# A change to a kernel

A Trainium2 kernel in raw Bass. Each change is traced through the code before it is run; then its result is given, and at the end why.

## The inputs

From the reference program:

~~~python
kernel_name = 'mk_adaln_d2_jaxref_r8_2cc54f'
~~~

The reference program's inputs, by name, type and shape:

~~~text
L0_attn_x: float32 [16, 256, 128]
L0_attn_Wq: float32 [128, 128]
L0_attn_Wv: float32 [128, 128]
L0_attn_Wc: float32 [128, 128]
L0_attn_Wp1: float32 [128, 128]
L0_attn_Wp2: float32 [128, 128]
L0_attn_identity: float32 [128]
L0_ffn_Wqkv: float32 [6, 128, 3072]
L0_ffn_q_scale: float32 [6, 64]
L0_ffn_k_scale: float32 [6, 64]
L0_ffn_Wo: float32 [6, 1024, 128]
L0_ffn_ln_g: float32 [6, 128]
L0_ffn_ln_b: float32 [6, 128]
L0_ffn_W1: float32 [6, 128, 682]
L0_ffn_b1: float32 [6, 682]
L0_ffn_W2: float32 [6, 341, 128]
L0_ffn_b2: float32 [6, 128]
L0_c: float32 [16, 128]
L0_wmod: float32 [128, 768]
L1_attn_wqkv: float32 [128, 144]
L1_attn_bqkv: float32 [144]
L1_attn_w_attn_out: float32 [128, 128]
L1_attn_b_attn_out: float32 [128]
L1_attn_w_in: float32 [128, 512]
L1_attn_conv_w: float32 [256, 4]
L1_attn_conv_b: float32 [256]
L1_attn_w_xproj: float32 [256, 40]
L1_attn_w_dt: float32 [8, 256]
L1_attn_b_dt: float32 [256]
L1_attn_A_log: float32 [256, 16]
L1_attn_Dp: float32 [256]
L1_attn_w_out: float32 [256, 128]
L1_ffn_router_w: float32 [128, 16]
L1_ffn_wg_r: float32 [16, 128, 32]
L1_ffn_wu_r: float32 [16, 128, 32]
L1_ffn_wd_r: float32 [16, 32, 128]
L1_ffn_wg_s: float32 [2, 128, 64]
L1_ffn_wu_s: float32 [2, 128, 64]
L1_ffn_wd_s: float32 [2, 64, 128]
L1_c: float32 [16, 128]
L1_wmod: float32 [128, 768]
~~~

## The kernel

This version passes the check below. Parts that the changes do not touch are left out, as marked.

~~~python
from contextlib import ExitStack
import numpy as np
import concourse.bass as bass
from concourse import mybir
ALU = mybir.AluOpType
ACT = mybir.ActivationFunctionType
AX = mybir.AxisListType
F32 = mybir.dt.float32
BF16 = mybir.dt.bfloat16
P = 128
B = 16
T = 256
# ... lines 13 to 17 left out
        self.nc, self.dram, self.out, self.ctx = nc, dram, out, ctx
    def sb(self, ctx, name, shape, dt=F32):
        return ctx.enter_context(self.nc.sbuf_tensor(name, shape, dt))
    def ps(self, ctx, name, shape, dt=F32):
        return ctx.enter_context(self.nc.psum_tensor(name, shape, dt))
def sems(nc, ctx, names):
    return [ctx.enter_context(nc.semaphore(n)) for n in names.split()]
def clear_released_semaphores(nc):
    ids = sorted(nc.released_uncleared_semaphores)
    nc.all_engine_barrier()
    first = ids[0]
    for this, after in zip(ids, ids[1:] + [None]):
        if after != this + 1:
            nc.gpsimd.sem_clear(range(first, this + 1))
            first = after
    nc.all_engine_barrier()
def setup_stage(k):
    nc, d = k.nc, k.dram
    with ExitStack() as ctx:
# ... lines 37 to 43 left out
        loaded, exped, siluing, silu_ready, mod_ready, gating, gate_ready = sems(
# ... lines 45 to 93 left out
def polar_schedule(low=1e-6):
    steps = []
# ... lines 96 to 104 left out
def polar_stage(k):
    nc, d = k.nc, k.dram
    steps = polar_schedule()
    with ExitStack() as ctx:
# ... lines 109 to 111 left out
        rows = k.sb(ctx, "polar_rows", [P, 2])
# ... lines 113 to 118 left out
        loaded, squared, rowed, summed, normed, scaled, gram, poly, next_x, next_t, stored = sems(
# ... lines 120 to 128 left out
        def _(act):
            act.wait_ge(summed, 1)
            nc.scalar.activation(norm[:, :], NN[:, :], ACT.Sqrt).then_inc(normed, 1)
            for n in range(len(steps)):
                act.wait_ge(next_x, n + 1)
                nc.scalar.activation(X[:, :, :], v(XN), ACT.Copy).then_inc(stored, 1)
        @block.vector
        def _(dve):
            nc.vector.memset(ones[:, :], 1.0).then_inc(squared, 1)
            dve.wait_ge(loaded, 64)
            nc.vector.tensor_tensor(sq[:, :, :], X[:, :, :], X[:, :, :], ALU.mult).then_inc(squared, 1)
            dve.wait_ge(squared, 2)
            nc.vector.tensor_reduce(rows[:, :], sq[:, :, :], AX.X, ALU.add).then_inc(rowed, 1)
# ... lines 142 to 147 left out
            last.then_inc(scaled, 1)
            for n, (a, b) in enumerate(steps):
# ... lines 150 to 159 left out
                nc.vector.tensor_copy(k.PT[:, :, :], v(TN)).then_inc(scaled, 1)
        @block.tensor
        def _(pe):
            pe.wait_ge(rowed, 1)
            nc.tensor.matmul(NN[:, :], ones[:, :], rows[:, :], start=True, stop=True).then_inc(summed, 1)
            for n in range(len(steps)):
                pe.wait_ge(scaled, n + 1)
                if n:
                    pe.wait_ge(stored, n)
# ... lines 169 to 178 left out
def rows_stage(k, which, pairs):
    nc = k.nc
    with ExitStack() as ctx:
        row_ps = k.ps(ctx, f"rows{which}_ps", [P, 2, 4, P])
        filled, copied = sems(nc, ctx, f"ro{which}_filled ro{which}_copied")
# ... lines 184 to 199 left out
def modulate_stage(k, which, xhat, scale_row, shift_row):
    nc = k.nc
    G = 4
    with ExitStack() as ctx:
        scaled, = sems(nc, ctx, f"mo{which}_scaled")
# ... lines 205 to 208 left out
        def _(dve):
            for i, g in enumerate(range(0, B, G)):
                nc.vector.tensor_tensor(h[:, g:g + G], h[:, g:g + G], wide(scale_row, g), ALU.mult).then_inc(scaled, 1)
                dve.wait_ge(scaled, i + 1)
                nc.vector.tensor_tensor(h[:, g:g + G], h[:, g:g + G], wide(shift_row, g), ALU.add)
def residual_stage(k, which, y, gate_row):
    nc = k.nc
    G = 4
    with ExitStack() as ctx:
        gated, = sems(nc, ctx, f"re{which}_gated")
# ... lines 219 to 232 left out
def norm_stage(k, which, xhat):
    nc = k.nc
    NG, G = 4, NT // 4
    with ExitStack() as ctx:
# ... lines 237 to 239 left out
        centred, squared, summed, meaned, rooted = sems(
# ... lines 241 to 254 left out
        def _(dve):
            for g in range(NG):
# ... lines 257 to 261 left out
                nc.vector.tensor_tensor(xhat[:, s, :], k.x[:, s, :], mean[:, s].unsqueeze(2).to_broadcast([P, G, P]),
                                        ALU.subtract).then_inc(centred, 1)
# ... lines 264 to 284 left out
def scan_stage(k, xhat, gate_row):
# ... lines 286 to 297 left out
    at = nup
# ... lines 299 to 307 left out
    with ExitStack() as ctx:
# ... lines 309 to 312 left out
        Wc = k.sb(ctx, "scan_WcT", [P, P])
# ... lines 314 to 327 left out
        (loaded, staged, turned, hT_ready, proj_ready, q_stored, v_stored, inited, z_ready, sq_ready, mean_ready,
         rinv_ready, combined, qv_ready, y_ready, gated, added, odds_moved, log_ready) = sems(
# ... lines 330 to 334 left out
        def _(sp):
            sp.dma_start(Wq[:, :], d["WqT"]).then_inc(loaded, 16)
            sp.dma_start(Wv[:, :], d["WvT"]).then_inc(loaded, 16)
            sp.dma_start(Wc[:, :], d["WcT"]).then_inc(loaded, 16)
            sp.dma_start(idn[:, :], d["L0_attn_identity"].rearrange("(p a) -> p a", a=1)).then_inc(loaded, 16)
# ... lines 340 to 346 left out
        def _(pe):
            for b in range(B):
# ... lines 349 to 355 left out
                pe.wait_ge(loaded, 64)
# ... lines 357 to 364 left out
            pe.wait_ge(inited, 3)
# ... lines 366 to 398 left out
        def _(act):
            nc.scalar.preload_act_table_set('natural_log_exp_and_others')
            for b in range(B):
# ... lines 402 to 407 left out
                nc.scalar.activation(vT[:, b, :], z_ps[:, b % 2, 0:T], ACT.Copy).then_inc(v_stored, 1)
# ... lines 409 to 418 left out
            act.wait_ge(inited, 3)
# ... lines 420 to 434 left out
        def _(dve):
            nc.vector.memset(avg[:, :], 1.0 / P).then_inc(inited, 1)
            nc.vector.memset(eps[:, :], 1e-8).then_inc(inited, 1)
            dve.wait_ge(loaded, 64)
            nc.vector.tensor_copy(E[:, 0, :], idn[:, 0:1].to_broadcast([P, B])).then_inc(inited, 1)
# ... lines 440 to 476 left out
DEPTH, HEADS, HD, WIN = 6, 16, 64, 32
INNER = HEADS * HD
FF = int(P * 4 * 2 / 3)
PAIRS = HEADS // 2
# ... lines 481 to 490 left out
    def __init__(self, nc, ctx, name, n=1):
        self.sem, self.n = ctx.enter_context(nc.semaphore(name)), n
    def at(self, u, j):
        return (u + 2) * self.n + j
# ... lines 495 to 498 left out
        self.I, self.k = I, k
# ... lines 500 to 528 left out
def fill_tables():
    count, first = 1, {}
# ... lines 531 to 539 left out
    count, last = start + here * (ROUNDS - 1), {}
# ... lines 541 to 560 left out
def transformer_stage(k, z):
    nc, d = k.nc, k.dram
    with ExitStack() as ctx:
        sb = lambda name, shape, dt=F32: k.sb(ctx, "tf_" + name, shape, dt)
# ... lines 565 to 613 left out
        ev = lambda name, n=1: Event(nc, ctx, "tf_" + name, n)
        consts, mults, zeroed, masks_ready, tabled, tables_saved, weights = sems(
            nc, ctx, "tf_consts tf_mults tf_zeroed tf_masks_ready tf_tabled tf_tables_saved tf_weights")
        filled, copied = sems(nc, ctx, "tf_filled tf_copied")
# ... lines 618 to 624 left out
        scored, maxed, centred, exped, den_sum, den_inv, prob_ready, o_copied, out_done, z_added = (
# ... lines 626 to 628 left out
        hidden, gelued, gated, y_done, y_added = ev("hidden", 3), ev("gelued", 3), ev("gated", 3), ev("y_done"), ev("y_added")
        block = ctx.enter_context(nc.Block())
        @block.sync
        def _(sp):
# ... lines 633 to 636 left out
            for l in range(DEPTH):
                sp.dma_start(mult[:, l, :, :], d["rope_scales"][l:l + 1, :, :].to_broadcast([P, 4, HD])).then_inc(mults, 16)
# ... lines 639 to 746 left out
        def _(pool):
# ... lines 748 to 760 left out
            def normalise(step, kind):
# ... lines 762 to 765 left out
                nc.gpsimd.tensor_tensor(v, v, rn[:, t, HEADS * kind:HEADS * (kind + 1)].unsqueeze(2)
                                        .to_broadcast([P, HEADS, HD]), ALU.mult).then_inc(normed.sem, 1)
# ... lines 768 to 794 left out
        def _(pe):
# ... lines 796 to 893 left out
            def output(step):
# ... lines 895 to 902 left out
                last.then_inc(out_done.sem, 1)
# ... lines 904 to 923 left out
            def narrow(step):
# ... lines 925 to 935 left out
                last.then_inc(y_done.sem, 1)
# ... lines 937 to 978 left out
        def _(act):
# ... lines 980 to 983 left out
            def copy_input(F, slot):
                act.wait_ge(filled, F + 1)
                nc.scalar.activation(xsT[:, slot, WIN:WIN + T], trans[:, 0, 0:T], ACT.Copy).then_inc(copied, 1)
# ... lines 987 to 1000 left out
            def copy_part(step, kind):
# ... lines 1002 to 1005 left out
                nc.scalar.activation(dst, src, ACT.Copy).then_inc(copied, 1)
# ... lines 1007 to 1011 left out
            def copy_probs(step):
                act.wait_ge(filled, place(step, "p") + 1)
                nc.scalar.activation(probT[:, step.t(3), :, :], flat2(trans).rearrange("p (a c) -> p a c", a=PAIRS),
                                     ACT.Copy).then_inc(copied, 1)
            def keep_out(step):
                act.wait_ge(pv_done.sem, pv_done.at(step.tile(3), 2))
                nc.scalar.activation(oT[:, step.t(3), :, :], flat2(mixed).rearrange("p (a c) -> p a c", a=PAIRS),
                                     ACT.Copy).then_inc(o_copied.sem, 1)
# ... lines 1020 to 1073 left out
        def _(dve):
# ... lines 1075 to 1127 left out
            def add_output(step):
                tau, t, unit = step.tile(4), step.t(4), step.unit(4)
                g, s = unit // 2, unit % 2 * 2 + t
                dve.wait_ge(out_done.sem, out_done.at(tau, 1))
# ... lines 1132 to 1154 left out
            def add_hidden(J, g):
                dve.wait_ge(y_done.sem, y_done.at(J, 1))
# ... lines 1157 to 1188 left out
QH, QD = 16, 8
QG, QS = 4, 4
# ... lines 1191 to 1203 left out
        self.I, self.k = I, k
# ... lines 1205 to 1218 left out
def mqa_stage(k, h):
# ... lines 1220 to 1222 left out
    with ExitStack() as ctx:
        sb = lambda name, shape, dt=F32: k.sb(ctx, "mq_" + name, shape, dt)
        Wq, Wk, Wv, Wout = sb("Wq", [P, QS, P]), sb("Wk", [P, P]), sb("Wv", [P, 32]), sb("Wout", [P, P])
# ... lines 1226 to 1246 left out
        ev = lambda name, n=1: Event(nc, ctx, "mq_" + name, n)
        loaded, inited, masked = sems(nc, ctx, "mq_loaded mq_inited mq_masked")
# ... lines 1249 to 1252 left out
        x_filled, qa_ready, ot_copied, back, inverted, o_ready, o_turned, oT_ready, y_done, y_added = (
            ev(n, TT) for n in "x_filled qa_ready ot_copied back inverted o_ready o_turned oT_ready y_done y_added".split())
        pv_done, kept, settled = ev("pv_done", 3), ev("kept", 4), ev("settled", 4)
        block = ctx.enter_context(nc.Block())
        @block.sync
        def _(sp):
            for e in hu_ready:
                e.start(sp)
            for dst, name in ((Wq[:, :, :], "mqa_Wq"), (Wk[:, :], "mqa_Wk"), (Wv[:, :], "mqa_Wv"),
                              (Wout[:, :], "L1_attn_w_attn_out"), (bq[:, :], "mqa_bq"), (bk[:, :], "mqa_bk"),
                              (bv[:, :], "mqa_bv"), (bout[:, :], "mqa_bout"), (mask32[:, :, :], "causal_mask")):
                sp.dma_start(dst, d[name]).then_inc(loaded, 16)
# ... lines 1265 to 1271 left out
        def _(pool):
            nc.gpsimd.memset(mx[:, :, :, :], 0.0).then_inc(inited, 1)
            nc.gpsimd.memset(ones[:, :], 1.0).then_inc(inited, 1)
            kept.start(pool)
            settled.start(pool)
            pool.wait_ge(loaded, 144)
            def keep(n, i, j):
# ... lines 1279 to 1283 left out
                nc.gpsimd.affine_select(heads, heads, pattern=[[0, 2 * QS], [1, P]], base=0, channel_multiplier=-1,
                                        compare_op=ALU.is_ge, fill=0.0).then_inc(kept.sem, 1)
# ... lines 1286 to 1293 left out
        def _(pe):
            for e in (f_filled, v_filled, scored, x_filled, e_filled, pv_done, back, o_turned, y_done):
                e.start(pe)
            pe.wait_ge(loaded, 144)
            pe.wait_ge(inited, 2)
            pe.wait_ge(masked, 2)
            def front(n, part):
# ... lines 1301 to 1306 left out
                else:
                    pe.wait_ge(f_copied.sem, f_copied.at(u, part))
# ... lines 1309 to 1358 left out
            def attend(n, lag, c):
# ... lines 1360 to 1362 left out
                else:
                    pe.wait_ge(kept.sem, kept.at(u, c + 2))
# ... lines 1365 to 1385 left out
            def output(n, t):
# ... lines 1387 to 1389 left out
                nc.tensor.matmul(back_ps[:, P:2 * P], ones[:, :], bout[:, :], start=False, stop=True).then_inc(y_done.sem, 1)
# ... lines 1391 to 1422 left out
        def _(act):
            for e in (f_copied, v_copied, exped, ot_copied, oT_ready):
                e.start(act)
            act.wait_ge(loaded, 144)
# ... lines 1427 to 1432 left out
            def front(n, part):
                u, p = n.unit(0), n.ring(0, 2)
                act.wait_ge(f_filled.sem, f_filled.at(u, part + 1))
# ... lines 1436 to 1451 left out
            def values(n):
# ... lines 1453 to 1456 left out
                nc.scalar.activation(V1[:, n.ring(1, 4), :, :], front_ps[:, 0:TT * 32].rearrange("p (t e) -> p t e", t=TT),
                                     ACT.Copy).then_inc(v_copied.sem, 1)
            def copy_product(n, lag, t):
# ... lines 1460 to 1462 left out
                nc.scalar.activation(OT[:, t, :], pv_ps[:, :], ACT.Copy).then_inc(ot_copied.sem, 1)
            def copy_out(n, lag, t):
                u = n.unit(lag)
                act.wait_ge(o_turned.sem, o_turned.at(u, t + 1))
                act.wait_ge(y_done.sem, y_done.at(u - 1, t + 1))
                nc.scalar.activation(oT[:, t, :], back_ps[:, 0:P], ACT.Copy).then_inc(oT_ready.sem, 1)
# ... lines 1469 to 1486 left out
        def _(dve):
            for e in (maxed, qa_ready, inverted, o_ready, y_added):
                e.start(dve)
            dve.wait_ge(loaded, 144)
            nc.vector.tensor_copy(mask[:, :, :], mask32[:, :, :]).then_inc(masked, 1)
            nc.vector.tensor_copy(identb[:, :], k.ident[:, :]).then_inc(masked, 1)
            dve.wait_ge(inited, 2)
# ... lines 1494 to 1506 left out
            def normalise(n, lag, t):
# ... lines 1508 to 1514 left out
                nc.vector.tensor_tensor(o[:, t, :, :, :], heads[:, :, :, 0:QD],
                                        dens.unsqueeze(3).to_broadcast([P, QS, QG, QD]), ALU.mult).then_inc(o_ready.sem, 1)
            def add_output(n, t):
                u = n.unit(3)
                dve.wait_ge(y_done.sem, y_done.at(u, t + 1))
# ... lines 1520 to 1530 left out
                        normalise(n, 3, 1)
                    if i == 2 and n.has(1):
                        shift(n, 1, 0)
                    if i == 3 and n.has(3):
                        add_output(n, 1)
                    if i == 4 and n.has(2):
                        normalise(n, 2, 0)
            all_turns(dve, body)
# ... lines 1539 to 1545 stand in the diff
    with ExitStack() as ctx:
        sb = lambda name, shape, dt=F32: k.sb(ctx, "mb_" + name, shape, dt)
        Win = sb("Win", [P, 2 * DI])
        taps = sb("taps", [P, DC, DI])
        Wc = sb("Wc", [P, DC, DI])
# ... lines 1551 to 1564 stand in the diff
        du = sb("du", [P, 2, NB, T])
        Csb = sb("Csb", [P, 2, PAIRS, 2, T])
        inp = sb("inp", [P, 4, 2, NB, T])
        state = sb("state", [P, 3, 2, NB, T])
        read = sb("read", [P, 3, 2, NB, T])
        yT = sb("yT", [P, 2, NB, T])
# ... lines 1571 to 1583 stand in the diff
        decayed, scanned, weighted, summed = (ev(n, PAIRS) for n in "decayed scanned weighted summed".split())
# ... lines 1585 to 1593 stand in the diff
                engine.wait_ge(event.sem, event.at(u, m + 1))
        @block.sync
        def _(sp):
            for e in stored + spread:
                e.start(sp)
# ... lines 1599 to 1618 stand in the diff
                nc.gpsimd.tensor_tensor(delta[:, v % 2, :, :], pos[:, :, :], soft[:, :, :], ALU.add)\
                    .then_inc(delta_ready.sem, 1)
# ... lines 1621 to 1626 stand in the diff
                    return
                if m == 0:
                    pool.wait_ge(spread[u % 2].sem, spread[u % 2].at(u // 2, 16))
                pool.wait_ge(scanned.sem, scanned.at(u, m + 1))
                wait_place(pool, summed, s, 3)
                nc.gpsimd.tensor_tensor(read[:, s % 3, :, :, :], state[:, s % 3, :, :, :],
# ... lines 1633 to 1661 stand in the diff
                                            xT[:, v % 2, DC - 1:DC - 1 + T], start=True, stop=True)
                last.then_inc(res_done.sem, 1)
# ... lines 1664 to 1670 stand in the diff
                pe.wait_ge(xd_ready.sem, xd_ready.at(v, 1))
                for b in range(NB):
                    last = nc.tensor.matmul(F1[:, b * T:(b + 1) * T], Wdt[:, b * P:(b + 1) * P], xd[0:DR, v % 2, :],
                                            start=True, stop=True)
                last.then_inc(dt_done.sem, 1)
            def spread_b(s):
                u, m = at_slot(s)
# ... lines 1678 to 1689 stand in the diff
                if u < 0:
                    return
                pe.wait_ge(weighted.sem, weighted.at(u, m + 1))
                if m == 0:
                    pe.wait_ge(yT_ready.sem, yT_ready.at(u - 1, 1))
                for j in range(2):
                    last = nc.tensor.matmul(y_ps[:, :], k.ident[:, :], read[:, s % 3, j, :, :],
                                            start=(m == 0 and j == 0), stop=False, skip_group_check=True)
                last.then_inc(summed.sem, 1)
                if m == PAIRS - 1:
                    for b in range(NB):
                        last = nc.tensor.matmul(y_ps[:, b * T:(b + 1) * T], D[:, b, :], uu[:, u % 3, b, :],
                                                start=False, stop=True, skip_group_check=True)
                    last.then_inc(y_done.sem, 1)
            def output(u):
                pe.wait_ge(yT_ready.sem, yT_ready.at(u, 1))
                pe.wait_ge(sres_ready.sem, sres_ready.at(min(u + 2, B - 1), 1))
                for t in range(TT):
                    for b in range(NB):
                        last = nc.tensor.matmul(F0[:, t * P:(t + 1) * P], yT[:, u % 2, b, t * P:(t + 1) * P],
# ... lines 1710 to 1737 stand in the diff
                act.wait_ge(res_done.sem, res_done.at(v - 2, 1))
                nc.scalar.activation(xT[:, v % 2, DC - 1:DC - 1 + T], F0[:, 0:T], ACT.Copy).then_inc(x_ready.sem, 1)
            def silus(v):
                act.wait_ge(conved.sem, conved.at(v, 1))
                act.wait_ge(y_done.sem, y_done.at(v - 3, 1))
                act.wait_ge(du_ready.sem, du_ready.at(v - 3, 1))
                for b in range(NB):
                    last = nc.scalar.activation(uu[:, v % 3, b, :], F1[:, b * T:(b + 1) * T], ACT.Silu,
                                                bias=conv_b[:, b:b + 1])
                last.then_inc(u_ready.sem, 1)
                act.wait_ge(res_done.sem, res_done.at(v, 1))
                act.wait_ge(yT_ready.sem, yT_ready.at(v - 3, 1))
                nc.scalar.activation(sres[:, v % 3, :, :], F0.rearrange("p (b t) -> p b t", b=NB), ACT.Silu)\
                    .then_inc(sres_ready.sem, 1)
                nc.scalar.preload_act_table_set('natural_log_exp_and_others')
            def copy_small(v):
# ... lines 1754 to 1760 stand in the diff
                for b in range(NB):
                    nc.scalar.activation(pos[:, b, :], F1[:, b * T:(b + 1) * T], ACT.Relu, bias=b_dt[:, b:b + 1])
                for b in range(NB):
                    last = nc.scalar.activation(soft[:, b, :], F1[:, b * T:(b + 1) * T], ACT.Abs, bias=b_dt[:, b:b + 1])
                last.then_inc(dt_taken.sem, 1)
                act.wait_ge(dt_taken.sem, dt_taken.at(v, 1))
                nc.scalar.activation(soft[:, :, :], soft[:, :, :], ACT.Exp, scale=-1.0).then_inc(grown.sem, 1)
            def soften(v):
                act.wait_ge(grown.sem, grown.at(v, 1))
                nc.scalar.activation(soft[:, :, :], soft[:, :, :], ACT.Ln, bias=1.0).then_inc(soft_ready.sem, 1)
            def decays(s):
# ... lines 1772 to 1774 left out
                if s == 0:
                    act.wait_ge(a_ready, 2)
                if m == 0:
                    act.wait_ge(delta_ready.sem, delta_ready.at(u, 1))
                wait_place(act, scanned, s, 2)
                for j in range(2):
                    for b in range(NB):
                        last = nc.scalar.activation(decay[:, s % 2, j, b, 1:T], delta[:, u % 2, b, 1:T], ACT.Exp,
# ... lines 1783 to 1800 stand in the diff
            for e in (inp_ready, scanned, yT_ready, out_added):
# ... lines 1802 to 1807 stand in the diff
                nc.vector.tensor_scalar(D[:, b, :], k.ident[:, :], Dp[:, b:b + 1], None, ALU.mult).then_inc(scaled, 1)
            dve.wait_ge(a_ready, 1)
            nc.vector.tensor_scalar(A[:, :, :], A[:, :, :], -1.0, None, ALU.mult).then_inc(a_ready, 1)
            def put_in(s):
                u, m = at_slot(s)
                if u < 0:
                    return
                if m == 0:
                    dve.wait_ge(du_ready.sem, du_ready.at(u, 1))
                dve.wait_ge(B_done.sem, B_done.at(u, m + 1))
                wait_place(dve, scanned, s, 4)
                nc.vector.tensor_tensor(inp[:, s % 4, :, :, :], du[:, u % 2, :, :].unsqueeze(1).to_broadcast([P, 2, NB, T]),
                                        Bps.rearrange("p (j t) -> p j t", j=2).unsqueeze(2)
                                        .to_broadcast([P, 2, NB, T]), ALU.mult).then_inc(inp_ready.sem, 1)
            def scan(s):
# ... lines 1823 to 1826 left out
                dve.wait_ge(decayed.sem, decayed.at(u, m + 1))
                wait_place(dve, weighted, s, 3)
# ... lines 1829 to 1831 left out
            def gate(u):
                dve.wait_ge(y_done.sem, y_done.at(u, 1))
                dve.wait_ge(out_done.sem, out_done.at(u - 2, 1))
                nc.vector.tensor_tensor(yT[:, u % 2, :, :], y_ps.rearrange("p (b t) -> p b t", b=NB), sres[:, u % 3, :, :],
                                        ALU.mult).then_inc(yT_ready.sem, 1)
            def add_output(u):
                dve.wait_ge(out_done.sem, out_done.at(u, 1))
                tiles = h[:, u * TT:(u + 1) * TT, :]
                nc.vector.tensor_tensor(tiles, tiles, F0[:, 0:TT * P].rearrange("p (t c) -> p t c", t=TT), ALU.add)\
                    .then_inc(out_added.sem, 1)
# ... lines 1842 to 1851 left out
def moe_stage(k, h, gate_row):
    nc, d = k.nc, k.dram
    NR = NE * MR
    with ExitStack() as ctx:
        sb = lambda name, shape, dt=F32: k.sb(ctx, "me_" + name, shape, dt)
# ... lines 1857 to 1871 left out
        one = sb("one", [P, 2, NE])
# ... lines 1873 to 1878 left out
        ev = lambda name, n=TT: Event(nc, ctx, "me_" + name, n)
        loaded, = sems(nc, ctx, "me_loaded")
# ... lines 1881 to 1889 left out
        def _(sp):
            for e in hu_ready:
                e.start(sp)
            for dst, name in ((Wg[:, :], "moe_Wg"), (Wu[:, :], "moe_Wu"), (Wsh[:, :], "moe_Wsh"),
                              (Wd[:, :, :], "moe_Wd"), (iota[:, :], "expert_numbers")):
                sp.dma_start(dst, d[name]).then_inc(loaded, 16)
# ... lines 1896 to 1902 left out
        def _(pe):
            for e in (turned, routed, up_done, hid_turned, y_done):
                e.start(pe)
            pe.wait_ge(loaded, 80)
# ... lines 1907 to 1924 left out
            def down(u, t):
                pe.wait_ge(scaled.sem, scaled.at(u, t + 1))
# ... lines 1927 to 1934 left out
                last.then_inc(y_done.sem, 1)
# ... lines 1936 to 1946 left out
        def _(act):
            for e in (hT_ready, exped, silued, hid_copied):
                e.start(act)
            def copy_turned(u, p):
                act.wait_ge(turned.sem, turned.at(u, 1))
                act.wait_ge(up_done.sem, up_done.at(u - 2, TT))
                nc.scalar.activation(hT[:, p, :], tr_ps[:, 0:T], ACT.Copy).then_inc(hT_ready.sem, 1)
# ... lines 1954 to 1961 left out
            def copy_hidden(u, t):
                act.wait_ge(hid_turned.sem, hid_turned.at(u, t + 1))
                nc.scalar.activation(hidT[:, t, 0:4, :], t_ps.rearrange("p (a c) -> p a c", a=4), ACT.Copy)
                nc.scalar.activation(hidT[:, t, 4, :], y_ps[:, P:2 * P], ACT.Copy).then_inc(hid_copied.sem, 1)
# ... lines 1966 to 1977 left out
        def _(dve):
# ... lines 1979 to 1981 left out
            dve.wait_ge(loaded, 80)
            def route(u, t):
# ... lines 1984 to 2003 left out
                nc.vector.tensor_scalar(weight[:, t, :], top[:, t, 0:2], wsum[:, t:t + 1], None, ALU.mult)\
                    .then_inc(weighted.sem, 1)
                dve.wait_ge(weighted.sem, weighted.at(u, t + 1))
# ... lines 2007 to 2013 left out
            def gate_hidden(u, t):
# ... lines 2015 to 2022 left out
                nc.vector.tensor_tensor(x, x, comb[:, t, :].unsqueeze(2).to_broadcast([P, NE, MR]), ALU.mult)\
                    .then_inc(scaled.sem, 1)
            def residual(u, t):
                dve.wait_ge(y_done.sem, y_done.at(u, t + 1))
                row = gate_row[:, u, :] if isinstance(u, int) else \
                    gate_row[:, bass.ds(u, 1), :].rearrange("p a c -> p (a c)")
                nc.vector.tensor_tensor(gy[:, t, :], y_ps[:, 0:P], row, ALU.mult).then_inc(gated.sem, 1)
# ... lines 2030 to 2039 left out
def store_stage(k):
    nc = k.nc
    with ExitStack() as ctx:
        stored, = sems(nc, ctx, "st_stored")
        block = ctx.enter_context(nc.Block())
        @block.sync
        def _(sp):
            sp.dma_start(k.out.rearrange("b (t p) d -> p (b t) d", p=P), k.x[:, :, :]).then_inc(stored, 16)
            sp.wait_ge(stored, 16)
def build(nc, dram, out):
    with ExitStack() as ctx:
# ... lines 2051 to 2079 left out
        with ExitStack() as third:
# ... lines 2081 to 2090 left out
            with ExitStack() as rows:
                gate_row = k.sb(rows, "gate_row2", [P, B, P])
# ... lines 2093 to 2095 left out
        with ExitStack() as fourth:
            y = k.sb(fourth, "y3", [P, NT, P])
            gate_row = k.sb(fourth, "gate_row3", [P, B, P])
            with ExitStack() as rows:
                scale_row = k.sb(rows, "scale_row3", [P, B, P])
                shift_row = k.sb(rows, "shift_row3", [P, B, P])
# ... lines 2102 to 2107 left out
def shape_constants():
    f = np.float32
    half = np.arange(0, HD, 2, dtype=f)
    inv_freq = f(1.0) / np.power(f(10000.0), half / f(HD))
    tok = np.arange(T, dtype=f)
    freqs = tok[:, None] * inv_freq[None, :]
    base_scale = (half + f(0.4 * HD)) / f(1.4 * HD)
    scale = np.power(base_scale[None, :], ((tok - f(T // 2)) / f(WIN // 2))[:, None])
    cos, sin = np.cos(freqs), np.sin(freqs)
    both = lambda x, y: np.concatenate([x, y], axis=1)
    inv = f(1.0) / scale
    rope = np.stack([both(cos * scale, cos * scale), both(-sin * scale, sin * scale),
                     both(cos * inv, cos * inv), both(-sin * inv, sin * inv)])
    rope = rope.reshape(4, TT, P, HD).transpose(2, 0, 1, 3).astype(f)
    i = np.arange(P)[:, None] % WIN
    j = np.arange(2 * WIN)[None, :]
    open_ = (j - WIN <= i) & (i <= j)
    first = open_ & ((np.arange(P)[:, None] >= WIN) | (j >= WIN))
    local = np.stack([np.where(first, 0, MASKED), np.where(open_, 0, MASKED)], axis=1).astype(f)
# ... lines 2127 to 2133 stand in the diff
def kernel(**inputs):
    import concourse.bacc as _bacc
    from concourse.bass_utils import run_bass_kernel_spmd as _run
    nc = _bacc.Bacc("TRN2", target_bir_lowering=False, num_devices=1)
    a = {name: np.asarray(value) for name, value in inputs.items()}
    arrays = {}
    arrays["L0_attn_x"] = a["L0_attn_x"]
    arrays["cT"] = np.stack([a["L0_c"].T, a["L1_c"].T], axis=1)
# ... lines 2142 to 2151 left out
    arrays["Wqkv_split"] = np.concatenate([qkv[:, :, :2 * INNER], v_columns], axis=2)
    arrays["W2_b2"] = np.pad(np.concatenate([a["L0_ffn_W2"], a["L0_ffn_b2"][:, None, :]], axis=1),
                             ((0, 0), (0, 3 * P - FF - 1), (0, 0)))
    sides = np.pad(a["L0_ffn_b1"].reshape(DEPTH, 2, FF), ((0, 0), (0, 0), (0, 3 * P - FF)))
    arrays["ff_b1"] = sides.reshape(DEPTH, 6, P).transpose(0, 2, 1)
    arrays["ln_gb"] = np.stack([a["L0_ffn_ln_g"].T, a["L0_ffn_ln_b"].T], axis=2)
    qs, ks = a["L0_ffn_q_scale"], a["L0_ffn_k_scale"]
    arrays["rope_scales"] = np.stack([qs, np.roll(qs, HD // 2, axis=1), ks, np.roll(ks, HD // 2, axis=1)], axis=1)
    w, bias = a["L1_attn_wqkv"], a["L1_attn_bqkv"]
    group = lambda v: np.pad(v.reshape(-1, QS, QG, QD), ((0, 0), (0, 0), (0, 0), (0, 32 - QD))).reshape(-1, QS, P)
    rows = lambda v: np.tile(np.pad(v, ((0, 0), (0, 32 - QD))), (1, QG))
    one = (np.arange(32) == QD).astype(np.float32)
    arrays.update(mqa_Wq=group(w[:, :P]), mqa_Wk=rows(w[:, P:P + QD]), mqa_Wv=np.pad(w[:, P + QD:], ((0, 0), (0, 32 - QD))),
                  mqa_bq=group(bias[None, :P])[0].T, mqa_bk=(rows(bias[None, P:P + QD])[0] + np.tile(one, QG))[:, None],
                  mqa_bv=np.pad(bias[None, P + QD:], ((0, 0), (0, 32 - QD))) + one,
                  mqa_bout=a["L1_attn_b_attn_out"][None, :], L1_attn_w_attn_out=a["L1_attn_w_attn_out"])
    blocks = lambda v: v.reshape(NB, P, -1).transpose(1, 0, 2)
# ... lines 2169 to 2175 stand in the diff
                  moe_Wsh=np.concatenate([wide(a["L1_ffn_wg_s"]), wide(a["L1_ffn_wu_s"]), a["L1_ffn_router_w"]], axis=1),
                  moe_Wd=down.reshape(HB, P, P).transpose(1, 0, 2))
    arrays.update(shape_constants())
    arrays = {"in_" + n: np.ascontiguousarray(v) for n, v in arrays.items()}
    dram = {n[3:]: nc.dram_tensor(n, v.shape, mybir.dt.from_np(v.dtype), kind="ExternalInput").ap()
            for n, v in arrays.items()}
    out = nc.dram_tensor("out_x", (B, T, P), F32, kind="ExternalOutput").ap()
    build(nc, dram, out)
    result = _run(nc, [arrays], core_ids=[0])
    return result.results[0]["out_x"]
~~~

## The check

Each version is built for the chip and then run in the instruction-level simulator with its race detector on. The run must end, and the outputs must be finite and agree with the reference within bounds. A version can fail by a data race, a semaphore race, a deadlock, NaN or inf, wrong values, a read of memory that it has not written, or a refusal by the build. The simulator fills memory that was never written with NaN and refuses most reads of bytes that still belong to an earlier tile. The race detector takes semaphore waits and drains, with what follows from them, as order. Queue order serves between TensorE's matmuls and transposes, except in the row-tile case below; on another engine it does not order a compute instruction's write after an earlier compute instruction's read, whatever the distance. It also counts as data races, when nothing orders them, two engines on one PSUM bank and 32-partition quadrant, reads included; two matmuls from different row tiles of one tiling mode into one bank and quadrant; and two Pool instructions in which different Q7 cores both read or both write the same 16 partitions, the cores being counted from each operand's start partition. A wait on an engine's compute instruction covers its earlier compute instructions. Most reads of SBUF or PSUM bytes last written under another tensor's name are refused, padding included.

## Change 1, to the kernel above

~~~diff
--- before.py
+++ after.py
@@ -1539,7 +1539,8 @@
 DI, DS, DC, DR = 2 * P, 16, 4, P // 16
 NB = DI // P
 PAIRS = DS // 2
-FRONT = PAIRS + 2
+FRONT = PAIRS + 3
+B_ROW, C_ROW, SMALL = 32, 64, 80
 def mamba_stage(k, h):
     nc, d = k.nc, k.dram
     SLOTS = range(-FRONT, B * PAIRS + 5)
@@ -1551,14 +1552,16 @@
         conv_b, b_dt, Dp = sb("conv_b", [P, NB]), sb("b_dt", [P, NB]), sb("Dp", [P, NB])
         D = sb("D", [P, NB, P])
         A = sb("A", [P, NB, DS])
-        Wx = sb("Wx", [P, NB, DR + 2 * DS])
+        Wx = sb("Wx", [P, NB, SMALL])
         Wdt = sb("Wdt", [DR, DI])
         Wout = sb("Wout", [P, NB, P])
-        sel = sb("sel", [DR + 2 * DS, DS])
+        sel32, sel = sb("sel32", [P, DS]), sb("sel", [P, DS], BF16)
         xT = sb("xT", [P, 2, DC - 1 + T])
         uu = sb("u", [P, 3, NB, T])
         sres = sb("sres", [P, 3, NB, T])
-        xd = sb("xd", [DR + 2 * DS, 2, T])
+        xd = sb("xd", [SMALL, 2, T])
+        split = sb("split", [P, 2, T], BF16)
+        left, mid = sb("left", [B_ROW + DS, T]), sb("mid", [B_ROW + DS, T], BF16)
         pos = sb("pos", [P, NB, T])
         soft = sb("soft", [P, NB, T])
         delta = sb("delta", [P, 2, NB, T])
@@ -1571,13 +1574,15 @@
         psum = k.ps(ctx, "mb_psum", [P, 8, 512])
         decay = psum[:, 0:4].rearrange("p (r j) (b t) -> p r j b t", r=2, b=NB)
         Bps, y_ps, F0, F1 = (psum[:, i] for i in range(4, 8))
-        kept = nc.dram_tensor("mb_kept", [2, 2 * DS, T], F32, kind="Internal").ap()
+        kept = nc.dram_tensor("mb_kept", [2, DS, T], F32, kind="Internal").ap()
         ev = lambda name, n=1: Event(nc, ctx, "mb_" + name, n)
-        loaded, scaled, a_ready, inited = sems(nc, ctx, "mb_loaded mb_scaled mb_a_ready mb_inited")
+        loaded, scaled, a_ready, inited, sel_ready = sems(nc, ctx, "mb_loaded mb_scaled mb_a_ready mb_inited mb_sel_ready")
         (turned, x_ready, conved, u_ready, res_done, sres_ready, small_done, xd_ready, dt_done, dt_taken, absolute, grown,
-         soft_ready, delta_ready, du_ready, y_done, yT_ready, out_done, out_added) = (ev(n) for n in (
+         soft_ready, delta_ready, du_ready, y_done, yT_ready, out_done, out_added, left_ready, mid_ready, mid_kept,
+         split_ready) = (ev(n) for n in (
              "turned x_ready conved u_ready res_done sres_ready small_done xd_ready dt_done dt_taken absolute grown "
-             "soft_ready delta_ready du_ready y_done yT_ready out_done out_added").split())
+             "soft_ready delta_ready du_ready y_done yT_ready out_done out_added left_ready mid_ready mid_kept "
+             "split_ready").split())
         stored = [ev("stored0", 16), ev("stored1", 16)]
         spread = [ev("spread0", 16), ev("spread1", 16)]
         B_done, inp_ready = ev("B_done", PAIRS), ev("inp_ready", PAIRS)
@@ -1585,9 +1590,9 @@
         block = ctx.enter_context(nc.Block())
         def at_slot(s):
             return (s // PAIRS, s % PAIRS) if 0 <= s < B * PAIRS else (-1, 0)
-        def front_at(s):
-            v, part = (s + FRONT) // PAIRS, (s + FRONT) % PAIRS
-            return (v if v < B else -1), part
+        def fronts_at(s):
+            first = (s + FRONT) // PAIRS
+            return [(v, s + FRONT - PAIRS * v) for v in (first - 1, first) if 0 <= v < B]
         def wait_place(engine, event, s, ring):
             u, m = at_slot(s - ring)
             if u >= 0:
@@ -1599,20 +1604,21 @@
             for dst, src in ((Win[:, :], d["L1_attn_w_in"]), (taps[:, :, :], d["mb_conv_rows"].to_broadcast([P, DC, DI])),
                              (conv_b[:, :], d["mb_conv_b"]), (b_dt[:, :], d["mb_b_dt"]), (Dp[:, :], d["mb_Dp"]),
                              (A[:, :, :], d["mb_A_log"]), (Wx[:, :, :], d["mb_Wx"]), (Wdt[:, :], d["L1_attn_w_dt"]),
-                             (Wout[:, :, :], d["mb_Wout"]), (sel[:, :], d["select"])):
+                             (Wout[:, :, :], d["mb_Wout"]), (sel32[:, :], d["select"])):
                 sp.dma_start(dst, src).then_inc(loaded, 16)
             for u in range(B):
                 p = u % 2
                 sp.wait_ge(xd_ready.sem, xd_ready.at(u, 1))
-                sp.dma_start(kept[p], xd[DR:DR + 2 * DS, p, :]).then_inc(stored[p].sem, 16)
+                sp.dma_start(kept[p], xd[C_ROW:C_ROW + DS, p, :]).then_inc(stored[p].sem, 16)
                 sp.wait_ge(stored[p].sem, stored[p].at(u // 2, 16))
                 sp.wait_ge(weighted.sem, weighted.at(u - 2, PAIRS))
-                sp.dma_start(Csb[:, p, :, :, :], kept[p:p + 1, DS:2 * DS, :].rearrange("o (m j) t -> o m j t", j=2)
+                sp.dma_start(Csb[:, p, :, :, :], kept[p:p + 1, :, :].rearrange("o (m j) t -> o m j t", j=2)
                              .to_broadcast([P, PAIRS, 2, T])).then_inc(spread[p].sem, 16)
         @block.gpsimd
         def _(pool):
-            for e in (delta_ready, du_ready, weighted):
+            for e in (delta_ready, du_ready, weighted, left_ready, split_ready):
                 e.start(pool)
+            nc.gpsimd.memset(split[:, :, :], 0.0).then_inc(inited, 1)
             nc.gpsimd.memset(xT[:, :, 0:DC - 1], 0.0).then_inc(inited, 1)
             def steps(v):
                 pool.wait_ge(soft_ready.sem, soft_ready.at(v, 1))
@@ -1621,6 +1627,16 @@
                 pool.wait_ge(delta_ready.sem, delta_ready.at(v, 1))
                 nc.gpsimd.tensor_tensor(du[:, v % 2, :, :], delta[:, v % 2, :, :], uu[:, v % 3, :, :], ALU.mult)\
                     .then_inc(du_ready.sem, 1)
+            def split_b(v):
+                rows = slice(B_ROW, B_ROW + DS)
+                pool.wait_ge(xd_ready.sem, xd_ready.at(v, 1))
+                nc.gpsimd.tensor_tensor(left[rows, :], xd[rows, v % 2, :], split[rows, v % 2, :], ALU.subtract)\
+                    .then_inc(left_ready.sem, 1)
+            def split_low(v):
+                rows = slice(B_ROW, B_ROW + DS)
+                pool.wait_ge(mid_ready.sem, mid_ready.at(v, 1))
+                nc.gpsimd.tensor_tensor(split[96:96 + DS, v % 2, :], left[rows, :], mid[rows, :], ALU.subtract)\
+                    .then_inc(split_ready.sem, 1)
             def weight(s):
                 u, m = at_slot(s)
                 if u < 0:
@@ -1633,29 +1649,36 @@
                                         Csb[:, u % 2, m, :, :].unsqueeze(2).to_broadcast([P, 2, NB, T]), ALU.mult)\
                     .then_inc(weighted.sem, 1)
             for s in SLOTS:
-                v, part = front_at(s)
                 weight(s - 1)
-                if part == 6 and v >= 0:
-                    steps(v)
+                for v, part in fronts_at(s):
+                    if part == 6:
+                        split_b(v)
+                    if part == 7:
+                        split_low(v)
+                    if part == 8:
+                        steps(v)
         @block.tensor
         def _(pe):
             for e in (turned, conved, res_done, small_done, dt_done, out_done, B_done, y_done, summed):
                 e.start(pe)
             pe.wait_ge(loaded, 160)
             pe.wait_ge(scaled, 1 + NB)
+            pe.wait_ge(sel_ready, 1)
+            pe.wait_ge(inited, 3)
             def turn(v):
                 pe.wait_ge(out_added.sem, out_added.at(v - 3, 1))
                 for t in range(TT):
                     last = nc.tensor.transpose(F0[:, t * P:(t + 1) * P], h[:, v * TT + t, :], k.ident[:, :])
                 last.then_inc(turned.sem, 1)
-            def convolve(v):
-                pe.wait_ge(x_ready.sem, x_ready.at(v, 1))
-                pe.wait_ge(dt_taken.sem, dt_taken.at(v - 1, 1))
-                for b in range(NB):
-                    for tap in range(DC):
-                        last = nc.tensor.matmul(F1[:, b * T:(b + 1) * T], Wc[:, tap, b * P:(b + 1) * P],
-                                                xT[:, v % 2, tap:tap + T], start=(tap == 0), stop=(tap == DC - 1))
-                last.then_inc(conved.sem, 1)
+            def convolve(v, b):
+                if b == 0:
+                    pe.wait_ge(x_ready.sem, x_ready.at(v, 1))
+                    pe.wait_ge(dt_taken.sem, dt_taken.at(v - 1, 1))
+                for tap in range(DC):
+                    last = nc.tensor.matmul(F1[:, b * T:(b + 1) * T], Wc[:, tap, b * P:(b + 1) * P],
+                                            xT[:, v % 2, tap:tap + T], start=(tap == 0), stop=(tap == DC - 1))
+                if b == NB - 1:
+                    last.then_inc(conved.sem, 1)
             def gate_in(v):
                 for b in range(NB):
                     last = nc.tensor.matmul(F0[:, b * T:(b + 1) * T], Win[:, DI + b * P:DI + (b + 1) * P],
@@ -1664,7 +1687,7 @@
             def narrow(v):
                 pe.wait_ge(u_ready.sem, u_ready.at(v, 1))
                 for b in range(NB):
-                    last = nc.tensor.matmul(F1[0:DR + 2 * DS, 0:T], Wx[:, b, :], uu[:, v % 3, b, :],
+                    last = nc.tensor.matmul(F1[0:SMALL, 0:T], Wx[:, b, :], uu[:, v % 3, b, :],
                                             start=(b == 0), stop=(b == NB - 1))
                 last.then_inc(small_done.sem, 1)
             def widen(v):
@@ -1678,12 +1701,13 @@
                 if u < 0:
                     return
                 if m == 0:
-                    pe.wait_ge(xd_ready.sem, xd_ready.at(u, 1))
+                    pe.wait_ge(split_ready.sem, split_ready.at(u, 1))
+                    pe.wait_ge(mid_kept.sem, mid_kept.at(u, 1))
                 pe.wait_ge(inp_ready.sem, inp_ready.at(u, m))
                 for j in range(2):
                     n = 2 * m + j
-                    last = nc.tensor.matmul(Bps[:, j * T:(j + 1) * T], sel[:, n:n + 1].to_broadcast([DR + 2 * DS, P]),
-                                            xd[:, u % 2, :], start=True, stop=True)
+                    last = nc.tensor.matmul(Bps[:, j * T:(j + 1) * T], sel[:, n:n + 1].to_broadcast([P, P]),
+                                            split[:, u % 2, :], start=True, stop=True)
                 last.then_inc(B_done.sem, 1)
             def add_states(s):
                 u, m = at_slot(s)
@@ -1710,28 +1734,29 @@
                                                 Wout[:, b, :], start=(b == 0), stop=(b == NB - 1))
                 last.then_inc(out_done.sem, 1)
             for s in SLOTS:
-                v, part = front_at(s)
                 add_states(s - 2)
                 spread_b(s + 2)
-                if v >= 0:
+                for v, part in fronts_at(s):
                     if part == 0:
                         turn(v)
-                    if part == 1:
-                        convolve(v)
+                    if part in (1, 2):
+                        convolve(v, part - 1)
+                    if part == 3:
                         gate_in(v)
-                    if part == 3:
+                    if part == 5:
                         narrow(v)
-                    if part == 4:
+                    if part == 6:
                         widen(v)
-                if s >= PAIRS and s % PAIRS == 3:
+                if s >= PAIRS and s % PAIRS == 2:
                     output(s // PAIRS - 1)
         @block.scalar
         def _(act):
-            for e in (x_ready, u_ready, sres_ready, xd_ready, dt_taken, absolute, grown, soft_ready, decayed):
+            for e in (x_ready, u_ready, sres_ready, xd_ready, dt_taken, absolute, grown, soft_ready, decayed, mid_ready,
+                      mid_kept):
                 e.start(act)
             nc.scalar.preload_act_table_set('natural_log_exp_and_others')
             act.wait_ge(loaded, 160)
-            act.wait_ge(inited, 2)
+            act.wait_ge(inited, 3)
             nc.scalar.activation(A[:, :, :], A[:, :, :], ACT.Exp).then_inc(a_ready, 1)
             def copy_x(v):
                 act.wait_ge(turned.sem, turned.at(v, 1))
@@ -1754,7 +1779,17 @@
                 act.wait_ge(small_done.sem, small_done.at(v, 1))
                 act.wait_ge(stored[v % 2].sem, stored[v % 2].at(v // 2 - 1, 16))
                 act.wait_ge(B_done.sem, B_done.at(v - 2, PAIRS))
-                nc.scalar.activation(xd[:, v % 2, :], F1[0:DR + 2 * DS, 0:T], ACT.Copy).then_inc(xd_ready.sem, 1)
+                act.wait_ge(left_ready.sem, left_ready.at(v - 2, 1))
+                rows = slice(B_ROW, B_ROW + DS)
+                nc.scalar.activation(split[rows, v % 2, :], F1[rows, 0:T], ACT.Copy)
+                nc.scalar.activation(xd[:, v % 2, :], F1[0:SMALL, 0:T], ACT.Copy).then_inc(xd_ready.sem, 1)
+            def split_mid(v):
+                rows = slice(B_ROW, B_ROW + DS)
+                act.wait_ge(left_ready.sem, left_ready.at(v, 1))
+                act.wait_ge(split_ready.sem, split_ready.at(v - 1, 1))
+                nc.scalar.activation(mid[rows, :], left[rows, :], ACT.Copy).then_inc(mid_ready.sem, 1)
+                act.wait_ge(mid_ready.sem, mid_ready.at(v, 1))
+                nc.scalar.activation(split[64:64 + DS, v % 2, :], mid[rows, :], ACT.Copy).then_inc(mid_kept.sem, 1)
             def bend(v):
                 act.wait_ge(dt_done.sem, dt_done.at(v, 1))
                 act.wait_ge(delta_ready.sem, delta_ready.at(v - 1, 1))
@@ -1783,18 +1818,18 @@
                                                     scale=A[:, b, 2 * m + j:2 * m + j + 1])
                 last.then_inc(decayed.sem, 1)
             for s in SLOTS:
-                v, part = front_at(s)
                 decays(s + 2)
-                if v >= 0:
+                for v, part in fronts_at(s):
                     if part == 0:
                         copy_x(v)
-                    if part == 2:
+                    if part == 4:
                         silus(v)
-                    if part == 3:
+                    if part == 5:
                         copy_small(v)
-                    if part == 4:
+                    if part == 6:
                         bend(v)
-                    if part == 5:
+                        split_mid(v)
+                    if part == 7:
                         soften(v)
         @block.vector
         def _(dve):
@@ -1802,6 +1837,7 @@
                 e.start(dve)
             nc.vector.memset(decay[:, :, :, :, 0:1], 0.0).then_inc(inited, 1)
             dve.wait_ge(loaded, 160)
+            nc.vector.tensor_copy(sel[:, :], sel32[:, :]).then_inc(sel_ready, 1)
             nc.vector.tensor_tensor(Wc[:, :, :], Win[:, 0:DI].unsqueeze(1).to_broadcast([P, DC, DI]), taps[:, :, :], ALU.mult)\
                 .then_inc(scaled, 1)
             for b in range(NB):
@@ -2127,7 +2163,9 @@
     even = (np.arange(P) // WIN % 2 == 0)[:, None, None]
     local = np.where(even, np.roll(local, WIN, axis=2), local)
     causal = np.where(np.arange(P)[None, :] <= np.arange(P)[:, None], 0, MASKED).astype(f)
-    select = np.eye(DR + 2 * DS, dtype=f)[:, DR:DR + DS]
+    select = np.zeros((P, DS), f)
+    for row in (32, 64, 96):
+        select[row:row + DS] = np.eye(DS, dtype=f)
     numbers = np.tile(np.arange(NE, dtype=f), (P, 1))
     return {"ident": np.eye(P, dtype=f), "rope": rope, "local_mask": local, "causal_mask": causal[:, None, :],
             "select": select, "expert_numbers": numbers}
@@ -2169,7 +2207,8 @@
     arrays.update(L1_attn_w_in=a["L1_attn_w_in"], mb_conv_rows=a["L1_attn_conv_w"].T.reshape(1, DC, DI),
                   mb_conv_b=blocks(a["L1_attn_conv_b"])[:, :, 0], mb_b_dt=blocks(a["L1_attn_b_dt"])[:, :, 0],
                   mb_Dp=blocks(a["L1_attn_Dp"])[:, :, 0], mb_A_log=blocks(a["L1_attn_A_log"]),
-                  mb_Wx=blocks(a["L1_attn_w_xproj"]), L1_attn_w_dt=a["L1_attn_w_dt"], mb_Wout=blocks(a["L1_attn_w_out"]))
+                  mb_Wx=np.concatenate([np.pad(part, ((0, 0), (0, 0), (0, rest))) for part, rest in zip(
+                      np.split(blocks(a["L1_attn_w_xproj"]), [DR, DR + DS], axis=2), (B_ROW - DR, B_ROW - DS, 0))], axis=2), L1_attn_w_dt=a["L1_attn_w_dt"], mb_Wout=blocks(a["L1_attn_w_out"]))
     wide = lambda v: v.transpose(1, 0, 2).reshape(P, -1)
     down = np.concatenate([a["L1_ffn_wd_r"].reshape(-1, P), a["L1_ffn_wd_s"].reshape(-1, P)])
     arrays.update(moe_Wg=wide(a["L1_ffn_wg_r"]), moe_Wu=wide(a["L1_ffn_wu_r"]),
~~~

### Trace

1. The hunks, in order.
- Constants: `FRONT` goes 10 → 11; `B_ROW, C_ROW, SMALL = 32, 64, 80`.
- Buffers: `Wx` [128,2,80], `xd` [80,2,256], `sel32` fp32, `sel` bf16 [128,16], `split` bf16 [128,2,256], `left` fp32 and `mid` bf16 [48,256].
- `kept` becomes [2,16,256]. New are the semaphore `sel_ready` and the events `left_ready`, `mid_ready`, `mid_kept`, `split_ready`.
- `fronts_at(s)` gives two units, with parts 0..15.
- SP: loads `sel32`, stores `xd[64:80]`, spreads all of `kept[p]`.
- Pool: memset of `split` (`inited` total 3), `split_b` at part 6, `split_low` at 7, `steps` at 8.
- PE: new opening waits; `convolve` by block at parts 1 and 2, `gate_in` 3, `narrow` 5, `widen` 6; `spread_b` reads `split`; `output` at `s % 8 == 2`.
- ACT: `copy_small` also writes `split[32:48]`; new `split_mid`; parts moved.
- DVE: `sel32` → `sel`. Host: `select` and the padded `mb_Wx`.

2. Slots. Unit v, part p runs at s = 8v − 11 + p. `turn` is at 8v−11, `convolve` at 8v−10 and 8v−9, `gate_in` at 8v−8, `silus` at 8v−7, `narrow` and `copy_small` at 8v−6. `widen`, `bend`, `split_mid` and `split_b` are at 8v−5, `split_low` and `soften` at 8v−4, `steps` at 8v−3. `spread_b` and `decays` of (v, m=0) are issued at 8v−2. `output(u)` is at 8u+10, which for u=15 is 130, inside `range(-11, 133)`. With `at(u, j) = (u+2)*n + j` each event starts at 2n; the body of `start` is left out.

3. Counts. SP still issues ten loads, 160. `inited` gets two Pool memsets and one DVE memset. Both waits ask for 3, the full total, so no mixture of increments meets them early. `sel_ready` has one increment and one wait for 1. The four new events are each started and incremented by one engine, once per unit.

4. Layout and values. `w_xproj` splits into 8, 16 and 16 columns, padded by 24, 16 and 0: 32+32+16 = 80. So dt sits at rows 0:8, B at 32:48 and C at 64:80, matching `xd[0:DR]`, `rows` and `xd[C_ROW:C_ROW + DS]`. `split` holds hi at 32:48, mid at 64:80 and low at 96:112. `select` has an identity at rows 32, 64 and 96, so column n sums hi+mid+low of B row n. All other rows are zero from the memset, under the name `split`, which PE awaits through `inited`. Three bf16 pieces carry about 24 bits, enough for an fp32 value. `narrow` writes all of `F1[0:80, 0:256]`, so `xd` is filled.

5. Bank F0, writers in PE order: `turn(v)` 8v−11, `gate_in(v)` 8v−8, `output(v−2)` 8v−6, `turn(v+1)` 8v−3.
- `turn(v+1)` waits `out_added.at(v-2, 1)`, the DVE read after `output(v−2)`. For v+1 = 1 the value is `at(-2,1)` = 1, already met. Is `silus(0)`'s read of F0 then covered? `widen(0)` precedes it on PE and waited `xd_ready(0)`, a later ACT instruction. It is covered.
- `gate_in(v)` follows `convolve(v, 0)`, which waited `x_ready(v)`, the copy out of F0.
- `output(u)` waits `sres_ready.at(min(u + 2, B - 1), 1)`; `silus(u+2)` is at 8u+9, one slot before. It needs `res_done(u+2)` from slot 8u+8, earlier on PE, so no cycle forms. `yT_ready(u)` needs `y_done(u)` from `add_states(8u+7)`, issued at 8u+9.
- `turn(v)` at 8v−11 needs `output(v−3)` at 8v−14, which lies before it. The DVE loop placing `gate` and `add_output` is left out.

6. Bank F1. `convolve(v,0)` waits `dt_taken(v−1)`. `narrow` waits `u_ready(v)`. `widen` waits `xd_ready(v)`, which is attached to the second copy in `copy_small` and so covers the first read of `F1[rows]` too. `conved` still rises once per unit, on b=1.

7. `split[32:48, v%2]`, written by ACT. Earlier readers are PE `spread_b(v−2)`, closed by `B_done.at(v - 2, PAIRS)`, and Pool `split_b(v−2)`, closed by the new `left_ready.at(v - 2, 1)`. The memset is closed by `act.wait_ge(inited, 3)`. `split[64:80]` is written later on ACT, after the same `B_done` wait. Its reader waits `mid_kept`.

8. `mid`. `split_mid(v)` writes it after `split_ready.at(v - 1, 1)`, the Pool read. The ACT read of `mid` by unit v−1 increments `mid_kept`; is it ordered before the rewrite? `left_ready(v)` follows `xd_ready(v)`, an ACT instruction issued after that read. Pool waited on it and ACT waits on Pool, which closes the chain.

9. `left[32:48]`. `split_b(v)` overwrites it. The ACT read of v−1 is covered by `xd_ready(v)`. The Pool read in `split_low(v−1)` needs more than queue order. Pool in `steps(v−1)` does `pool.wait_ge(delta_ready.sem, delta_ready.at(v, 1))` on its own later instruction at 8v−11, which covers `split_low(v−1)` at 8v−12 and precedes `split_b(v)` at 8v−5. That wait closes it.

10. `split[96:112, v%2]` by `split_low(v)`. `mid_ready(v)` comes after ACT's `B_done(v−2)` wait and its `left_ready(v)` wait, so both the PE read and the `left` write are ordered. For v=0, is the memset, written by core 6 when counted from partition 0, ordered before this write by core 0? `xd_ready(0)` follows ACT's `inited` 3, so yes.

11. Different Q7 cores on the same partitions. `split_b` reads `split[32:48]` and `xd[32:48]`; no other Pool instruction reads them. `left` is always addressed from partition 32, so the core is the same. `steps` and `weight` touch other tensors, from partition 0, where partitions 32:48 belong to core 2, while `split_b` reaches them with core 0. If the rule goes by partitions rather than bytes, `weight(s−1)` just before `split_b` is unordered with it: `weight` at slot 8v−5 increments `weighted`, and `split_b` waits only `xd_ready(v)`, which does not follow from it. The check's wording says "the same 16 partitions" and does not settle whether different tensors count. This suspicion stays open from v=1 on. For v=0 no `weight` precedes, and the `xT` memset is covered by `inited`.

12. Operands. Both SBUF inputs start at partition 32 in each Pool subtraction, which satisfies the equal-start rule in the Trainium skill, "VectorE: DVE Perf Modes". The output of `split_low` starts at 96 with inputs at 32, and the ACT copy goes 32 → 64. The Trainium skill, "GPSIMD Engine Reference", ties a core to its own 16 partitions for ordinary compute, yet gives cores 2 and 6 reach to both 32–47 and 96–111. It states no build refusal, so legality is plausible and not proven. No Pool operand is in PSUM. The matmul is bf16 by bf16 with K=128 into fp32 PSUM.

13. Cycles. `split_mid(0)` needs `split_b(0)`, which needs `copy_small(0)`, one slot earlier. `copy_small(v)` at 8v−6 needs `B_done(v−2, 8)`, issued at 8v−11. `decays(8v)` at 8v−2 needs `steps(v)` at 8v−3, which needs `soften(v)` at 8v−4. On Pool, `weight(8v−6)` before `split_b(v)` needs `decays(8v−6)` from slot 8v−8 and the C spread of v−1, both earlier. `silus(v)` needs `y_done(v−3)`, from 8v−15. Every edge points backwards. `steps(v)` rewrites `du[v%2]` after `weight` waited on scans of unit v−1, which cover DVE's reads of v−2.

14. Weighing. Values, counts and byte-level orders close. SBUF grows by about 3 KiB per partition; the total cannot be formed. Two doubts remain possible: the Q7 rule of step 11, if applied across tensors, and a refusal of the partition shift of step 12. Neither is certain from the printed lines. The riskiest new access is the rewrite of `left` in `split_b`, closed by the `delta_ready` wait in `steps`. The forecast is a pass, with a data race report as the likeliest alternative.

Verdict before the run: it passes the check (chance of passing: 62 in 100).

### Result

The version failed with a data race.

~~~text
RaceCondition: Serialization hazard (Pool instruction with Q7 core 0 reading SBUF partitions 32-47 then Pool instruction with Q7 core 2 reading SBUF partitions 32-47): the earlier instruction is Pool instruction #1221 and engine Pool is only synchronized with Pool instructions through #1220 when the current instruction issues; two Q7 cores both reading, or both writing, the same 16 SBUF partitions at the same time can corrupt data and hang the Pool engine (seen on trn2 hardware). Make the Pool engine wait for the earlier instruction's completion before it issues the current one.
Earlier instruction:
I-16863 :  PL TensorTensor wait:S[mb_mid_ready]>=3 out=[dt.bfloat16@mb_split_set+49152:[[512, 16], [1, 256]]] in=[dt.float32@mb_left_set+8192:[[256, 16], [1, 256]], dt.bfloat16@mb_mid_set+8192:[[256, 16], [1, 256]]] op=AluOpType.subtract  update:S[mb_split_ready]++1
Current instruction:
I-16865 :  PL TensorTensor wait:S[mb_soft_ready]>=3 out=[dt.float32@mb_delta_set:[[1024, 128], [1, 512]]] in=[dt.float32@mb_pos_set:[[512, 128], [1, 512]], dt.float32@mb_soft_set:[[512, 128], [1, 512]]] op=AluOpType.add  update:S[mb_delta_ready]++1
~~~

## Trying a fix

Step 11 raised this rule for `weight` before `split_b`, but not the reported pair. Earlier is `split_low(0)` (`mb_mid_ready` >= 3): its inputs start at partition 32, so core 0 reads 32-47. Current is `steps(0)` (`mb_soft_ready` >= 3): its inputs start at 0, so core 2 reads 32-47. `mb_soft_ready` does not follow `split_ready`, hence Pool is known only through #1220. The new offset subtractions set it off. The same slip stands on both sides of `split_b` and `split_low`: `weight(8v-6)` precedes the first, `weight(8v-5)` lies between, and `weight(8v-4)` follows, m = 2, 3, 4 of unit v-1. A repair that keeps the offset subtractions on Pool must fence each one before and after. Waits inside the two functions cover every neighbour at once.

~~~diff
--- before.py
+++ after.py
@@ -1631,11 +1631,15 @@
                 rows = slice(B_ROW, B_ROW + DS)
                 pool.wait_ge(xd_ready.sem, xd_ready.at(v, 1))
+                pool.wait_ge(weighted.sem, weighted.at(v - 1, 3))
                 nc.gpsimd.tensor_tensor(left[rows, :], xd[rows, v % 2, :], split[rows, v % 2, :], ALU.subtract)\
                     .then_inc(left_ready.sem, 1)
+                pool.wait_ge(left_ready.sem, left_ready.at(v, 1))
             def split_low(v):
                 rows = slice(B_ROW, B_ROW + DS)
                 pool.wait_ge(mid_ready.sem, mid_ready.at(v, 1))
+                pool.wait_ge(weighted.sem, weighted.at(v - 1, 4))
                 nc.gpsimd.tensor_tensor(split[96:96 + DS, v % 2, :], left[rows, :], mid[rows, :], ALU.subtract)\
                     .then_inc(split_ready.sem, 1)
+                pool.wait_ge(split_ready.sem, split_ready.at(v, 1))
             def weight(s):
                 u, m = at_slot(s)
~~~

The `weighted` counts are 8(v+1)+3 and 8(v+1)+4, exactly the last `weight` before each subtraction; at v=0 they are 11 and 12, below the likely starting value 16, and `inited` covers the memsets. The trailing waits order the next full-width instruction. All four wait on earlier Pool instructions, so no cycle forms and no space is added. A later fault in unprinted DVE lines or in values remains possible; a pass is likely. Chance of passing: 85 in 100.

The patched version passed the check.

The patched version passed, so the run bears out the ordering cause; it was not run on a chip, and no run tested any one of the four waits alone. The patch cures the fault: completion waits now separate core 0's subtractions from full-width neighbours. It gives up the overlap of Pool's cores there and keeps the whole change. The `weighted` waits could stand in the slot loop before parts 6 and 7. The starting value 16 rests on the left-out body of `start`.

## Why change 1 failed

The rule comes from the check and the message: two Pool instructions in which different Q7 cores both read, or both write, the same 16 partitions need a completion wait or an explicit drain between them, whatever the tensors. Before the change the Pool operands printed in `mamba_stage` all started at partition 0, so each partition belonged to the same core in every one of these instructions.

The message says that the overlap can corrupt data and hang the Pool engine, as seen on trn2.

The trace in hindsight. Step 11 found the rule and the core mismatch, then left them open: the wording "does not settle whether different tensors count". The rule speaks of cores and partitions and names no tensor, so it applied as written. The step also looked only backwards from `split_b`: "For v=0 no `weight` precedes". Listing what Pool issues after the subtractions of unit 0 would have shown the fault there. Step 14 ranked it merely possible and named the `left` rewrite as riskiest.

The pair step 11 did name, `weight` before `split_b`, is closed in the patched version by the wait for `weighted.at(v - 1, 3)`. The partition shift doubted in step 12 remains there and builds. Step 12's use of cores 2 and 6 for partitions 32–47 and 96–111 does not fit these operands: cores are counted from the operand's start partition, so core 0 handles them. The slots of step 2 hold.

To carry over. When a change adds a Pool instruction whose operand starts at a partition other than 0, list the Pool instructions before and after it from the first unit on, and look for a completion wait, direct or through another engine, or an explicit drain of Pool, wherever different cores, each counted from its operand's start partition, both read, or both write, the same 16 partitions, even in unrelated tensors.
